# A change to a kernel

A Trainium2 kernel in raw Bass. Each change is traced through the code before it is run; then its result is given, and at the end why.

## The kernel

This version passes the check below. Parts that the changes do not touch are left out, as marked.

~~~python
from contextlib import ExitStack
import concourse.bass as bass
from concourse import mybir
F32 = mybir.dt.float32
F32R = mybir.dt.float32r
ALU = mybir.AluOpType
ACT = mybir.ActivationFunctionType
AX_X = mybir.AxisListType.X
P = 128
EPS = 1e-5
def cross_attention(nc, x, ctx, w_text, b_text, w_audio, b_audio, w_out, b_out,
                    g1, beta1, g2, beta2, g_out, beta_out, out):
    B, L, D = x.shape
    _, S, DA = ctx.shape
    H = w_text.shape[1]
    KD, KA, KH = D // P, DA // P, H // P
    SCALE = float(H) ** -0.5
    assert D == H == 4 * P and DA % P == 0 and S < P
    T = 2
    ROWS = T * P
    STEPS = B * L // ROWS
    PER_BATCH = L // ROWS
    BS = B * S
    KEYS = [(at, min(P, BS - at)) for at in range(0, BS, P)]
    SW = S + 3
    SC = S + 1
    X_AT, X_ROW = 16, D + 32
    B_AT = 512 - P - SW
    QUAD_AT, QUAD_W = B_AT + SW - 1, D + 2
    LIN_B, SCORE_B, NX_B = SW - 1, 0, S
    LIN_A, SCORE_A, NX_A = 0, 1, S + 1
    WIDTH = [SW + D] + [D - k * P + SW for k in range(1, KD)]
    OFFSET = [sum(WIDTH[:k]) for k in range(KD)]
    Y_AT = [OFFSET[0] + SW] + OFFSET[1:]
    COLS = sum(WIDTH)
    FEAT_AT = [OFFSET[0]] + [OFFSET[k] + D - k * P for k in range(1, KD)]
    SCORE_AT = [FEAT_AT[0] + SCORE_B] + [FEAT_AT[k] + SCORE_A for k in range(1, KD)]
    LIN_AT = [FEAT_AT[0] + LIN_B] + [FEAT_AT[k] + LIN_A for k in range(1, KD)]
    NX_AT = [FEAT_AT[0] + NX_B] + [FEAT_AT[k] + NX_A for k in range(1, KD)]
    with ExitStack() as stack:
        def sb(name, shape, dt=F32):
            return stack.enter_context(nc.sbuf_tensor(name, shape, dt))
        def sem(name):
            return stack.enter_context(nc.semaphore(name))
        psT = stack.enter_context(nc.psum_tensor("psT", [P, 512], F32))
        psY = stack.enter_context(nc.psum_tensor("psY", [P, T, 1024], F32))
        psE = stack.enter_context(nc.psum_tensor("psE", [P, 512], F32))
        psO = stack.enter_context(nc.psum_tensor("psO", [P, 512], F32))
        psD = stack.enter_context(nc.psum_tensor("psD", [P, 512], F32))
        B_BANK = (psY[:, 0, 0:512], psY[:, 1, 0:512])
        A_BANK = (psY[:, 0, 512:1024], psY[:, 1, 512:1024])
        ident = sb("ident", [P, P])
        proj_hi = sb("proj_hi", [P, B, COLS], F32R)
        proj_lo = sb("proj_lo", [P, B, COLS], F32R)
        val_hi = sb("val_hi", [P, B, H], F32R)
        val_lo = sb("val_lo", [P, B, H], F32R)
        score_c = sb("score_c", [P, B, SC])
        score_d = psD[:, 0:BS].rearrange("p (b s) -> p b s", b=B)
        floor = psD[:, BS:BS + 2 * T]
        gain = sb("gain", [P, H])
        shift = sb("shift", [P, H])
        neg_half = sb("neg_half", [P, 4])
# ... lines 63 to 67 left out
        sc_part = sb("sc_part", [P, T, SC])
        stat = sb("stat", [P, B, 2 * T])
        stat_eps = sb("stat_eps", [P, B, 2 * T])
        rstd = sb("rstd", [P, B, 2 * T])
        logits = sb("logits", [P, 2, T, S])
        neg_max = sb("neg_max", [P, B, T])
        prob = sb("prob", [P, 2, T, S])
        prob_sum = sb("prob_sum", [P, B, T])
        inv_sum = sb("inv_sum", [P, B, T])
        prob_hi = sb("prob_hi", [S, 2, T * P], F32R)
        prob_lo = sb("prob_lo", [S, 2, T * P], F32R)
        hid = sb("hid", [P, 2, T, H])
        shift2 = sb("shift2", [P, B, T])
        zs = sb("zs", [P, B, T, H])
        waste_dve = sb("waste_dve", [P, 4, H + 32], mybir.dt.bfloat16)
        waste_act = sb("waste_act", [P, 2, H], mybir.dt.bfloat16)
        VECS = (g1, g2, beta2, b_audio, beta1, b_text)
# ... lines 85 to 108 left out
        def borrow(where, n):
            used[where] += n
            assert used[where] <= room[where].shape[1]
            return room[where][:, used[where] - n:used[where]]
        values = borrow(0, B * H)
        vbuf = values[:, 0:len(KEYS) * H].rearrange("p (n h) -> p n h", n=len(KEYS))
# ... lines 115 to 121 left out
        diag = borrow(1, BS)
        assert len(KEYS) <= KA
        vb_hi = wa[:, 0:len(KEYS), :].bitcast(F32R)
        wt = xs_rows[:, 0:2, :, X_AT:X_AT + D].rearrange("p b t d -> p (b t) d")
        wo = xs_rows[:, 2:4, :, X_AT:X_AT + D].rearrange("p b t d -> p (b t) d")
        assert KH * D == B * H
        wtT_hi, wtT_lo = val_hi, val_lo
        wt_loaded = [sem(f"wt_loaded{k}") for k in range(KD)]
        wa_loaded = sem("wa_loaded")
        wo_loaded = [sem(f"wo_loaded{n}") for n in range(2)]
        ctx_loaded, vec_loaded = sem("ctx_loaded"), sem("vec_loaded")
        bt_loaded, bo_loaded = sem("bt_loaded"), sem("bo_loaded")
        gs_loaded, t_copied = sem("gs_loaded"), sem("t_copied")
# ... lines 135 to 148 left out
        wo_hi_ready, wo_ready, val_placed = sem("wo_hi_ready"), sem("wo_ready"), sem("val_placed")
        vsum_ready, vmean_ready = sem("vsum_ready"), sem("vmean_ready")
        val_psum, val_ready, val_hi_ready, val_lo_ready = sem("val_psum"), sem("val_ready"), sem("val_hi_ready"), sem("val_lo_ready")
# ... lines 152 to 154 left out
        W_BANK = (psT[:], B_BANK[0], psD[:], psO[:])
        V_BANK = (A_BANK[0], A_BANK[1], B_BANK[1], psE[:])
        VAL_BANK = (psT[:], B_BANK[0], A_BANK[1])
        KSQ = (kSq0, A_BANK[1][:, 0:BS], B_BANK[1][:, 0:BS], psE[:, 0:BS])
        M_BANK = (B_BANK[0], A_BANK[0], psO[:], A_BANK[1])
        C_BANK, D_BANK = psE[:], psD[:]
# ... lines 161 to 166 left out
        rstd_ready = sem("rstd_ready")
        logits_ready = sem("logits_ready")
        max_ready = sem("max_ready")
        prob_ready = sem("prob_ready")
        inv_ready, probT_psum = sem("inv_ready"), sem("probT_psum")
        prob_hi_ready, prob_lo_ready = sem("prob_hi_ready"), sem("prob_lo_ready")
        mix_psum, hid_ready, sq_ready = sem("mix_psum"), sem("hid_ready"), sem("sq_ready")
        shift2_ready = sem("shift2_ready")
        z_ready, zg_ready, out_ready = sem("z_ready"), sem("zg_ready"), sem("out_ready")
        LAST = STEPS - 1
        GAIN_P, SHIFT_P, MIX_P = psT[:], B_BANK[0], A_BANK[1]
        gain_p_ready, shift_p_ready, early_gain, gained_ready, out_tail = sem("gain_p_ready"), sem("shift_p_ready"), sem("early_gain"), sem("gained_ready"), sem("out_tail")
        SEGMENTS = sum(1 for at, w in KEYS for q in range(B) if max(q * S, at) < min((q + 1) * S, at + w))
        f32 = lambda ap: ap.bitcast(F32)
        def pipeline(eng, body, first):
            for b in range(1, B):
                body(b, 0, lambda lag, b=b: b - lag >= 0)
            for k in range(1, first):
                for b in range(B):
                    body(b, k, lambda lag, s=k * B + b: s - lag >= 0)
            with eng.Fori(first, STEPS // B) as i:
                for b in range(B):
                    body(b, i, lambda lag: True)
            body(0, STEPS // B, lambda lag: lag > 0)
        assert T == 2 and B == 4
        def wait_if_positive(eng, s, per, i, const):
            value = per * B * i + const
            if isinstance(i, int) and value <= 0:
                return
            eng.wait_ge(s, value)
        block = stack.enter_context(nc.Block())
        @block.sync
        def _(sp):
            wt_rows = w_text.rearrange("(k p) h -> p k h", p=P)
            for k in range(2):
                sp.dma_start(wt[:, k, :], wt_rows[:, k, :]).then_inc(wt_loaded[k], 16)
            sp.dma_start(cx, ctx.rearrange("b s d -> s b d")).then_inc(ctx_loaded, 16)
            for k in range(2, KD):
                sp.dma_start(wt[:, k, :], wt_rows[:, k, :]).then_inc(wt_loaded[k], 16)
            sp.dma_start(wa[:], w_audio.rearrange("(k p) h -> p k h", p=P)).then_inc(wa_loaded, 16)
            wo_rows = w_out.rearrange("(k p) h -> p k h", p=P)
            sp.wait_ge(wt_loaded[2], 16)
            for n in range(2):
                sp.dma_start(wo[:, 2 * n:2 * n + 2, :], wo_rows[:, 2 * n:2 * n + 2, :]).then_inc(wo_loaded[n], 16)
            def copy_gram(k):
                at, n = Y_AT[k], D - k * P
                for buf, made in ((proj_hi, g_hi), (proj_lo, g_lo)):
                    sp.wait_ge(made, k + 1)
                    one = f32(buf[:, 0:1, at:at + n])
                    sp.dma_start(f32(buf[:, 1:B, at:at + n]), one.to_broadcast([P, B - 1, n])).then_inc(t_copied, 16)
            def body(b, i, live):
                if live(0):
                    if isinstance(i, int) and i == 0:
                        if b == 0:
                            sp.wait_ge(wtT_psum, KH)
                            sp.wait_ge(lin_ready, 2)
                        if b == 1:
                            copy_gram(0)
                            sp.wait_ge(lin_ready, KD)
                        if b == 2:
                            for k in range(1, KD):
                                copy_gram(k)
                            sp.wait_ge(wo_ready, KH)
                    for t in range(T):
                        wait_if_positive(sp, hid_ready, T, i, T * (b - B) + t + 1)
                        src = x[b, bass.ds(i * ROWS, ROWS), :].rearrange("(p t) d -> p t d", t=T)[:, t, :]
                        sp.dma_start(xs[:, b, t, :], src).then_inc(x_loaded[b][t], 16)
                if isinstance(i, int) and (i, b) == (0, B - 1):
                    sp.wait_ge(m_psum, KD)
                    for n, (at, w) in enumerate(KEYS):
                        for made, src, dst in ((val_hi_ready, f32(vb_hi), val_hi), (val_lo_ready, vbuf, val_lo)):
                            sp.wait_ge(made, n + 1)
                            for q in range(B):
                                lo, hi = max(q * S, at), min((q + 1) * S, at + w)
                                if lo < hi:
                                    sp.dma_start(f32(dst[lo - q * S:hi - q * S, q, :]), src[lo - at:hi - at, n, :]).then_inc(val_placed, 16)
                if live(6):
                    q, j = (b - 6) % B, i + (b - 6) // B
                    wait_if_positive(sp, out_ready, T, i, T * (b - 6) + T)
                    dst = out[q, bass.ds(j * ROWS, ROWS), :].rearrange("(p t) d -> p t d", t=T)
                    sp.dma_start(dst, zs[:, q, :, :]).then_inc(out_stored[q], 16)
            for b in range(B):
                body(b, 0, lambda lag, b=b: b - lag >= 0)
# ... lines 250 to 256 left out
            for q, t, done, count in ((LAST - 2, 0, out_ready, T * (LAST - 2) + 1), (LAST - 1, 0, out_tail, 1),
                                      (LAST - 1, 1, out_tail, 2), (LAST, 0, out_tail, 3),
                                      (LAST - 2, 1, out_ready, T * (LAST - 2) + 2), (LAST, 1, out_tail, 4)):
                sp.wait_ge(done, count)
                dst = out[q % B, bass.ds(q // B * ROWS, ROWS), :].rearrange("(p t) d -> p t d", t=T)[:, t, :]
                sp.dma_start(dst, zs[:, q % B, t, :]).then_inc(out_stored[q % B], 16)
            for b in range(B):
                sp.wait_ge(out_stored[b], 16 * (PER_BATCH + (1 if b >= B - 3 else 0)))
        @block.gpsimd
        def _(pool):
            nc.gpsimd.memset(ident[:], 1.0).then_inc(pool_own, 1)
            nc.gpsimd.memset(mean_of, 1.0 / H).then_inc(ones_ready, 1)
            nc.gpsimd.memset(ones, 1.0).then_inc(ones_ready, 1)
# ... lines 270 to 285 left out
            def keys_lo(k):
                pool.wait_ge(vT_ready, k + 1)
                pool.wait_ge(vT_hi_ready, k + 1)
                nc.gpsimd.tensor_tensor(vT_lo[:, k, :], vT[:, k, :], f32(vT_hi[:, k, :]), ALU.subtract).then_inc(vT_lo_ready, 1)
            def out_lo(k):
                pool.wait_ge(wo_hi_ready, k + 1)
                nc.gpsimd.tensor_tensor(wo_lo[:, k, :], wo[:, k, :], f32(wo_hi[:, k, :]), ALU.subtract).then_inc(wo_ready, 1)
            keys_lo(0)
            out_lo(0)
# ... lines 295 to 315 left out
            def gain_of(b, i, t, lag):
                q = (b - lag) % B
                wait_if_positive(pool, z_ready, T, i, T * (b - lag) + t + 1)
                nc.gpsimd.tensor_tensor(zs[:, q, t, :], zs[:, q, t, :], gain[:], ALU.mult).then_inc(zg_ready, 1)
            def shift_of(b, i, t, lag):
                q = (b - lag) % B
                wait_if_positive(pool, zg_ready, T, i, T * (b - lag) + t + 1)
                nc.gpsimd.tensor_tensor(zs[:, q, t, :], zs[:, q, t, :], shift[:], ALU.add).then_inc(out_ready, 1)
            def body(b, i, live):
                if live(2) or live(4):
                    wait_if_positive(pool, stat_ready, 1, i, b - 1)
                    nc.gpsimd.tensor_tensor(rstd[:, b, :], stat_eps[:, b, :], neg_half[:], ALU.pow).then_inc(rstd_ready, 1)
                if live(4):
                    q = (b - 4) % B
                    wait_if_positive(pool, rstd_ready, 1, i, b - 1)
                    nc.gpsimd.tensor_tensor(shift2[:, q, :], sc[:, q, :, S], rstd[:, b, T:2 * T], ALU.mult).then_inc(shift2_ready, 1)
                if live(5):
                    gain_of(b, i, 1, 5)
                    shift_of(b, i, 1, 5)
                if isinstance(i, int) and i == STEPS // B:
                    pool.wait_ge(early_gain, 1)
                    nc.gpsimd.tensor_tensor(zs[:, b, 0, :], zs[:, b, 0, :], shift[:], ALU.add).then_inc(out_ready, 1)
                elif live(4):
                    gain_of(b, i, 0, 4)
                    shift_of(b, i, 0, 4)
            pipeline(pool, body, 2)
            def root(n, q, at, w):
                pool.wait_ge(stat_ready, n)
                nc.gpsimd.tensor_tensor(rstd[:, q, at:at + w], stat_eps[:, q, at:at + w], neg_half[:, 0:w], ALU.pow).then_inc(rstd_ready, 1)
            def mean_shift(n, j):
                pool.wait_ge(rstd_ready, n)
                nc.gpsimd.tensor_tensor(shift2[:, j % B, :], sc[:, j % B, :, S], rstd[:, j % B, T:2 * T], ALU.mult).then_inc(shift2_ready, 1)
            root(STEPS, (LAST + 2) % B, 0, 2 * T)
            mean_shift(STEPS, LAST - 2)
            def late_gain(j, t):
                pool.wait_ge(z_ready, T * j + t + 1)
                nc.gpsimd.tensor_tensor(zs[:, j % B, t, :], zs[:, j % B, t, :], gain[:], ALU.mult).then_inc(zg_ready, 1)
            def late_shift(j, t):
                pool.wait_ge(zg_ready, T * j + t)
                nc.gpsimd.tensor_tensor(zs[:, j % B, t, :], zs[:, j % B, t, :], shift[:], ALU.add).then_inc(out_ready, 1)
# ... lines 356 to 364 left out
        def _(act):
# ... lines 366 to 369 left out
            def load_row(row, v, loaded):
                act.dma_start(row[:], v.rearrange("(a h) -> a h", a=1).to_broadcast([P, H])).then_inc(loaded, 16)
            def text_sum(n, k):
                act.wait_ge(wt_loaded[k], 16)
                act.wait_ge(act_own, n + 1)
                nc.scalar.activation(waste_act[:, 0, :], wt[:, k, :], ACT.Copy, scale=-1.0 / H,
                                     accum_out=sums[:, k:k + 1]).then_inc(act_own, 1)
            def audio(k):
                act.wait_ge(vT_psum, k + 1)
                for dst, made in ((vT, vT_ready), (vT_hi, vT_hi_ready)):
                    nc.scalar.activation(dst[:, k, :], V_BANK[k][:, 0:BS], ACT.Identity,
                                         bias=vec_cols[:, 3 * KH + k:3 * KH + k + 1]).then_inc(made, 1)
            nc.scalar.activation(mean_r, mean_of, ACT.Copy).then_inc(mean_r_ready, 1)
            def out_hi(n):
                act.wait_ge(wo_loaded[n], 16)
                for k in (2 * n, 2 * n + 1):
                    nc.scalar.activation(wo_hi[:, k, :], wo[:, k, :], ACT.Copy).then_inc(wo_hi_ready, 1)
# ... lines 387 to 405 left out
            def t_hi(k):
                act.wait_ge(g_psum, k + 1)
                for at, n, skip in ((Y_AT[k], P, 0), (Y_AT[k] + P, D - (k + 1) * P, P))[:KD - k]:
                    last = nc.scalar.activation(proj_hi[:, 0, at:at + n], W_BANK[k][:, skip:skip + n], ACT.Copy,
                                                scale=1.0 if skip == 0 else 2.0)
                last.then_inc(g_hi, 1)
# ... lines 412 to 418 left out
            def value_hi(n):
                w = KEYS[n][1]
                act.wait_ge(vmean_ready, n + 1)
                nc.scalar.activation(vb_hi[0:w, n, :], vbuf[0:w, n, :], ACT.Identity, bias=vmean[0:w, 1, n:n + 1]).then_inc(val_hi_ready, 1)
            for k in range(KH):
                act.wait_ge(kn_ready, k + 1)
                nc.scalar.activation(kT[:, k, :], kT[:, k, :], ACT.Identity,
                                     bias=vec_cols[:, 2 * KH + k:2 * KH + k + 1]).then_inc(kT_ready, 1)
                if k >= 1:
                    act.wait_ge(kT_ready, k)
                    nc.scalar.activation(kg_hi[:, k - 1, :], kT[:, k - 1, :], ACT.Copy, scale=g1s[:, k - 1:k]).then_inc(kg_hi_ready, 1)
            act.wait_ge(kT_ready, KH)
            nc.scalar.activation(kg_hi[:, KH - 1, :], kT[:, KH - 1, :], ACT.Copy, scale=g1s[:, KH - 1:KH]).then_inc(kg_hi_ready, 1)
            def hi_part(b, i, t):
                wait_if_positive(act, xT_psum, T, i, T * b + t + 1)
                wait_if_positive(act, proj_psum, T, i, T * (b - 2) + t + 1)
                nc.scalar.activation(x_hi[:, b % 2, t, :], psT[:], ACT.Copy).then_inc(x_hi_ready, 1)
            hi_part(0, 0, 0)
            act.wait_ge(cd_rows_psum, 1)
            nc.scalar.activation(cd_rows[:], C_BANK[0:2, 0:BS], ACT.Copy).then_inc(cd_rows_ready, 1)
            hi_part(0, 0, 1)
            for k in range(KD):
                act.wait_ge(m_psum, k + 1)
                nc.scalar.activation(proj_hi[:, :, SCORE_AT[k]:SCORE_AT[k] + S],
                                     M_BANK[k][:, 0:BS].rearrange("p (b s) -> p b s", b=B), ACT.Copy).then_inc(m_hi, 1)
                if k < len(KEYS):
                    value_hi(k)
            def square(b, i, t):
                q = (b - 3) % B
                wait_if_positive(act, hid_ready, T, i, T * (b - 3) + t + 1)
                wait_if_positive(act, sq_ready, T, i, T * (b - 4) + t + 1)
                nc.scalar.activation(waste_act[:, t, :], hid[:, (b - 3) % 2, t, :], ACT.Square,
                                     bias=sc[:, q, t, S:S + 1],
                                     accum_out=stat[:, (b + 1) % B, T + t:T + t + 1]).then_inc(sq_ready, 1)
            def normalise(b, i, t):
                q = (b - 4) % B
                wait_if_positive(act, shift2_ready, 1, i, b - 3)
                stored = i + (b - 4) // B
                if t == 0 and (not isinstance(stored, int) or stored > 0):
                    act.wait_ge(out_stored[q], 16 * stored)
                nc.scalar.activation(zs[:, q, t, :], hid[:, b % 2, t, :], ACT.Identity,
                                     bias=shift2[:, q, t:t + 1], scale=rstd[:, b, T + t:T + t + 1]).then_inc(z_ready, 1)
            def exponentials(b, i):
                q = (b - 2) % B
                wait_if_positive(act, max_ready, 1, i, b - 1)
                wait_if_positive(act, probT_psum, 1, i, b - 3)
                for t in range(T):
                    nc.scalar.activation(prob[:, b % 2, t, :], logits[:, b % 2, t, :], ACT.Exp,
                                         bias=neg_max[:, q, t:t + 1],
                                         accum_out=prob_sum[:, q, t:t + 1]).then_inc(prob_ready, 1)
            def prob_round(b, i):
                wait_if_positive(act, probT_psum, 1, i, b - 1)
                wait_if_positive(act, mix_psum, T, i, T * (b - 4) + T)
                nc.scalar.activation(prob_hi[:, b % 2, :], psE[0:S, 0:T * P], ACT.Copy).then_inc(prob_hi_ready, 1)
            def body(b, i, live):
                if live(0):
                    hi_part(b, i, 0)
                else:
                    params(GAIN_P, gain, x_lo_ready, T * STEPS, gain_p_ready)
                if live(3):
                    square(b, i, 0)
                if live(4):
                    normalise(b, i, 0)
                if live(2):
                    exponentials(b, i)
                if live(0):
                    hi_part(b, i, 1)
                if live(2):
                    prob_round(b, i)
                if live(3):
                    square(b, i, 1)
                if live(4):
                    normalise(b, i, 1)
            def params(where, row, freed, count, made):
                act.wait_ge(freed, count)
                nc.scalar.activation(where, row[:], ACT.Copy).then_inc(made, 1)
            pipeline(act, body, 1)
            END = STEPS // B
            params(SHIFT_P, shift, quad_ready, T * LAST + 1, shift_p_ready)
            normalise(1, END, 0)
            exponentials(1, END)
            prob_round(1, END)
            square(1, END, 0)
            square(1, END, 1)
            normalise(1, END, 1)
            for t in range(T):
                square(2, END, t)
        @block.vector
        def _(dve):
            own = [0]
            def link(ins):
                own[0] += 1
                ins.then_inc(dve_own, 1)
                dve.wait_ge(dve_own, own[0])
            def centre_text(n):
                k = 2 * n
                dve.wait_ge(wt_loaded[k], 16)
                link(nc.vector.reduce_sum(sums[:, 8 + k:9 + k], wt[:, k, :], axis=AX_X))
                link(nc.vector.tensor_scalar(sums[:, k:k + 1], sums[:, 8 + k:9 + k], -1.0 / H, None, ALU.mult))
                nc.vector.tensor_scalar(wt[:, k, :], wt[:, k, :], sums[:, k:k + 1], None, ALU.add).then_inc(wc_ready, 1)
                dve.wait_ge(act_own, n + 2)
                nc.vector.tensor_scalar(wt[:, k + 1, :], wt[:, k + 1, :], sums[:, k + 1:k + 2], None, ALU.add).then_inc(wc_ready, 1)
            centre_text(0)
            centre_text(1)
            dve.wait_ge(vec_psum, 1)
            nc.vector.tensor_copy(vec_cols[:], psE[:, 0:len(VECS) * KH]).then_inc(vec_ready, 1)
            for k in range(KH):
                dve.wait_ge(wtT_hi_ready, k + 1)
                nc.vector.tensor_tensor(wtT_lo[:, k, :], W_BANK[k], f32(wtT_hi[:, k, :]), ALU.subtract).then_inc(wtT_lo_ready, 1)
            dve.wait_ge(bt_loaded, 16)
            link(nc.vector.reduce_sum(sums[:, 4:5], bt_rows[:], axis=AX_X))
            link(nc.vector.tensor_scalar(sums[:, 5:6], sums[:, 4:5], -1.0 / H, None, ALU.mult))
            nc.vector.tensor_scalar(bt_rows[:], bt_rows[:], sums[:, 5:6], None, ALU.add).then_inc(bc_ready, 1)
            dve.wait_ge(vec_ready, 1)
            nc.vector.scalar_tensor_tensor(cd_cols[:, :, 0], vec_cols[:, 5 * KH:6 * KH], sums[:, 5:6], g1s, ALU.add, ALU.mult).then_inc(cd_cols_ready, 1)
            nc.vector.tensor_scalar(cd_cols[:, :, 1], vec_cols[:, 4 * KH:5 * KH], SCALE, None, ALU.mult).then_inc(cd_cols_ready, 1)
            def linear(k):
                nc.vector.tensor_tensor_reduce(out=waste_dve[:, k, 0:H], in0=wt[:, k, :], in1=bt_rows[:], scale=2.0, scalar=0.0,
                                               op0=ALU.mult, op1=ALU.add, accum_out=lin[:, k:k + 1]).then_inc(lin_ready, 1)
# ... lines 538 to 541 left out
            def t_lo(k):
                dve.wait_ge(g_hi, k + 1)
                for at, n, skip in ((Y_AT[k], P, 0), (Y_AT[k] + P, D - (k + 1) * P, P))[:KD - k]:
                    last = nc.vector.scalar_tensor_tensor(proj_lo[:, 0, at:at + n], W_BANK[k][:, skip:skip + n],
                                                          1.0 if skip == 0 else 2.0, f32(proj_hi[:, 0, at:at + n]),
                                                          ALU.mult, ALU.subtract)
                last.then_inc(g_lo, 1)
            def lo_part(b, i, t):
                wait_if_positive(dve, x_hi_ready, T, i, T * b + t + 1)
                nc.vector.tensor_tensor(x_lo[:, b % 2, t, :], psT[:], f32(x_hi[:, b % 2, t, :]),
                                        ALU.subtract).then_inc(x_lo_ready, 1)
            dve.wait_ge(mean_psum, 1)
            for k in range(KH):
                nc.vector.tensor_tensor(kT[:, k, :], vT[:, k, :], A_BANK[0][:, 0:BS], ALU.subtract).then_inc(kc_ready, 1)
            t_lo(0)
            for k in range(1, KH):
                dve.wait_ge(ksq_ready, k + 1)
                if k > 1:
                    dve.wait_ge(ksqsum_ready, k - 1)
                nc.vector.tensor_tensor(kSqSum, kSq0 if k == 1 else kSqSum, KSQ[k], ALU.add).then_inc(ksqsum_ready, 1)
            link(nc.vector.memset(kvar[:], 1.0))
            t_lo(1)
# ... lines 564 to 580 left out
            def value(n):
                w = KEYS[n][1]
                dve.wait_ge(val_psum, n + 1)
                nc.vector.tensor_tensor_reduce(out=vbuf[0:w, n, :], in0=VAL_BANK[n][0:w, :], in1=bo_rows[0:w, :], scale=1.0, scalar=0.0,
                                               op0=ALU.add, op1=ALU.add, accum_out=vmean[0:w, 0, n:n + 1]).then_inc(val_ready, 1)
                dve.wait_ge(val_ready, n + 1)
                nc.vector.tensor_scalar(vmean[0:w, 1, n:n + 1], vmean[0:w, 0, n:n + 1], -1.0 / H, None, ALU.mult).then_inc(vmean_ready, 1)
            def value_lo(n):
                w = KEYS[n][1]
                dve.wait_ge(val_hi_ready, n + 1)
                nc.vector.scalar_tensor_tensor(vbuf[0:w, n, :].bitcast(F32R), vbuf[0:w, n, :], vmean[0:w, 1, n:n + 1],
                                               f32(vb_hi[0:w, n, :]), ALU.add, ALU.subtract).then_inc(val_lo_ready, 1)
# ... lines 593 to 599 left out
            for k in range(KH):
                dve.wait_ge(kg_hi_ready, k + 1)
                nc.vector.scalar_tensor_tensor(kg_lo[:, k, :], kT[:, k, :], g1s[:, k:k + 1], f32(kg_hi[:, k, :]),
                                               ALU.mult, ALU.subtract).then_inc(kg_lo_ready, 1)
            value(2)
            lo_part(0, 0, 0)
            lo_part(0, 0, 1)
            dve.wait_ge(dve_own, own[0])
            for k in range(KD):
                dve.wait_ge(m_hi, k + 1)
                dst = slice(SCORE_AT[k], SCORE_AT[k] + S)
                nc.vector.tensor_tensor(proj_lo[:, :, dst], M_BANK[k][:, 0:BS].rearrange("p (b s) -> p b s", b=B),
                                        f32(proj_hi[:, :, dst]), ALU.subtract).then_inc(m_lo, 1)
                if k == 0:
                    dve.wait_ge(cd_psum, 1)
                    nc.vector.tensor_copy(score_c[:, :, 0:S], C_BANK[:, 0:BS].rearrange("p (b s) -> p b s", b=B)).then_inc(cd_ready, 1)
                    dve.wait_ge(cd_psum, 2)
                    link(nc.vector.memset(floor, H * EPS))
# ... lines 618 to 620 left out
            def part_of_scores(b, i, t):
                q = (b - 1) % B
                wait_if_positive(dve, projB_psum, T, i, T * (b - 1) + t + 1)
                nc.vector.tensor_tensor(sc_part[:, t, :], psY[:, t, B_AT:B_AT + SC], score_c[:, q, :], ALU.add).then_inc(part_ready, 1)
            def scores_and_quad(b, i, t):
                q = (b - 1) % B
                wait_if_positive(dve, proj_psum, T, i, T * (b - 1) + t + 1)
                wait_if_positive(dve, part_ready, T, i, T * (b - 1) + t + 1)
                at = 512 + D - P + SCORE_A
                nc.vector.tensor_tensor(sc[:, q, t, :], psY[:, t, at:at + SC], sc_part[:, t, :], ALU.add).then_inc(sc_ready, 1)
                nc.vector.tensor_tensor_reduce(out=waste_dve[:, t, 0:QUAD_W], in0=psY[:, t, QUAD_AT:QUAD_AT + QUAD_W],
                                               in1=xs_rows[:, q, t, X_AT - 1:X_AT + D + 1], scale=1.0, scalar=sums[:, 6:7],
                                               op0=ALU.mult, op1=ALU.add,
                                               accum_out=stat[:, (b + 1) % B, t:t + 1]).then_inc(quad_ready, 1)
            def guard(b, i, live):
                if live(2):
                    wait_if_positive(dve, quad_ready, T, i, T * (b - 2) + T)
                wait_if_positive(dve, sq_ready, T, i, T * (b - 4) + T)
                nc.vector.scalar_tensor_tensor(stat_eps[:, b, :], stat[:, b, :], H * EPS, floor, ALU.add, ALU.max).then_inc(stat_ready, 1)
            def residual(b, i, t, mixed=None):
                q = (b - 3) % B
                wait_if_positive(dve, mix_psum, T, i, T * (b - 3) + t + 1)
                wait_if_positive(dve, inv_ready, 1, i, b - 2)
                wait_if_positive(dve, z_ready, T, i, T * (b - 5) + t + 1)
                nc.vector.scalar_tensor_tensor(hid[:, (b - 3) % 2, t, :], psO[:] if mixed is None else mixed, inv_sum[:, q, t:t + 1],
                                               xs[:, q, t, :], ALU.mult, ALU.add).then_inc(hid_ready, 1)
            def shifted_logits(b, i):
                q = (b - 2) % B
                wait_if_positive(dve, rstd_ready, 1, i, b - 1)
                wait_if_positive(dve, sc_ready, T, i, T * (b - 2) + T)
                wait_if_positive(dve, prob_ready, T, i, T * (b - 4) + T)
                for t in range(T):
                    nc.vector.scalar_tensor_tensor(logits[:, b % 2, t, :], sc[:, q, t, 0:S], rstd[:, b, t:t + 1],
                                                   score_d[:, q, :], ALU.mult, ALU.add).then_inc(logits_ready, 1)
                wait_if_positive(dve, logits_ready, T, i, T * (b - 2) + T)
                nc.vector.reduce_max(neg_max[:, q, :], logits[:, b % 2, :, :], axis=AX_X, negate=True).then_inc(max_ready, 1)
            def inverse_sum(b, i):
                q = (b - 2) % B
                wait_if_positive(dve, prob_ready, T, i, T * (b - 2) + T)
                nc.vector.reciprocal(inv_sum[:, q, :], prob_sum[:, q, :]).then_inc(inv_ready, 1)
            def prob_rest(b, i):
                wait_if_positive(dve, prob_hi_ready, 1, i, b - 1)
                nc.vector.tensor_tensor(prob_lo[:, b % 2, :], psE[0:S, 0:T * P], f32(prob_hi[:, b % 2, :]),
                                        ALU.subtract).then_inc(prob_lo_ready, 1)
            def body(b, i, live):
                if live(2) or live(4):
                    guard(b, i, live)
                if live(3):
                    residual(b, i, 0)
                if live(0):
                    lo_part(b, i, 0)
                if live(2):
                    shifted_logits(b, i)
                if live(1):
                    part_of_scores(b, i, 0)
                    scores_and_quad(b, i, 0)
                if live(3):
                    residual(b, i, 1)
                if live(0):
                    lo_part(b, i, 1)
                if live(2):
                    inverse_sum(b, i)
                    if not live(0):
                        dve.wait_ge(gain_p_ready, 1)
                        wait_if_positive(dve, z_ready, T, i, T * (b - 4) + 1)
                        nc.vector.tensor_tensor(zs[:, b, 0, :], zs[:, b, 0, :], GAIN_P, ALU.mult).then_inc(early_gain, 1)
                    prob_rest(b, i)
                if live(1):
                    part_of_scores(b, i, 1)
                    scores_and_quad(b, i, 1)
            def gained(j, t):
                q = j % B
                dve.wait_ge(hid_ready, T * j + t + 1)
                dve.wait_ge(out_stored[q], 16 * (PER_BATCH - 1))
                nc.vector.scalar_tensor_tensor(zs[:, q, t, :], hid[:, j % 2, t, :], sc[:, q, t, S:S + 1], GAIN_P,
                                               ALU.add, ALU.mult).then_inc(gained_ready, 1)
            def scaled(j, t, roots, gains):
                q = j % B
                dve.wait_ge(shift_p_ready, 1)
                dve.wait_ge(rstd_ready, roots)
                dve.wait_ge(gained_ready, gains)
                nc.vector.scalar_tensor_tensor(zs[:, q, t, :], zs[:, q, t, :], rstd[:, q, T + t:T + t + 1], SHIFT_P,
                                               ALU.mult, ALU.add).then_inc(out_tail, 1)
            def late_guard(j, at, w, squares):
                dve.wait_ge(sq_ready, squares)
                nc.vector.scalar_tensor_tensor(stat_eps[:, j % B, at:at + w], stat[:, j % B, at:at + w], H * EPS, floor[:, 0:w],
                                               ALU.add, ALU.max).then_inc(stat_ready, 1)
            pipeline(dve, body, 2)
            END = STEPS // B
# ... lines 710 to 728 left out
        def _(pe):
            def parts3(a_hi, a_lo, b_hi, b_lo):
                return (a_hi, b_hi), (a_hi, b_lo), (a_lo, b_hi)
            def keep_busy(count, bank):
                for n in range(count):
                    nc.tensor.matmul(bank[:, 0:P], ident[:], ident[:], start=True, stop=True)
            def text_transposes(j):
                pe.wait_ge(wc_ready, j + 1)
                for k in range(KH):
                    last = nc.tensor.transpose(W_BANK[k][:, j * P:(j + 1) * P], wt[:, j, k * P:(k + 1) * P], ident[:])
                    if j == KD - 1:
                        last.then_inc(wtT_psum, 1)
            def audio_product(k):
                for j in range(KA):
                    last = nc.tensor.matmul(V_BANK[k][:, 0:BS], wa[:, j, k * P:(k + 1) * P], cxT[:, j, :],
                                            start=(j == 0), stop=(j == KA - 1))
                last.then_inc(vT_psum, 1)
# ... lines 746 to 768 left out
            def gram(k):
                passes = [(h, a, w) for h in range(KH) for a, w in parts3(wtT_hi, wtT_lo, wtT_hi, wtT_lo)]
                for n, (h, a, w) in enumerate(passes):
                    last = nc.tensor.matmul(W_BANK[k][:, 0:D - k * P], a[:, h, k * P:(k + 1) * P], w[:, h, k * P:D],
                                            start=(n == 0), stop=(n == len(passes) - 1))
                last.then_inc(g_psum, 1)
# ... lines 775 to 790 left out
            def values_product(n):
                at, keys = KEYS[n]
                passes = [(h, a, w) for h in range(KH) for a, w in parts3(vT_hi, vT_lo, wo_hi, wo_lo)]
                for m, (h, a, w) in enumerate(passes):
                    last = nc.tensor.matmul(VAL_BANK[n][0:keys, :], a[:, h, at:at + keys], w[:, h, :],
                                            start=(m == 0), stop=(m == len(passes) - 1))
                last.then_inc(val_psum, 1)
            def key_scales():
                pe.wait_ge(diag_ready, 1)
                for at, w in KEYS:
                    last = nc.tensor.matmul(A_BANK[0][:, at:at + w], ones[0:w, :], diag[0:w, at:at + w], start=True, stop=True)
                last.then_inc(krows_psum, 1)
# ... lines 803 to 810 left out
            def transpose_x(b, i, t):
                pe.wait_ge(x_loaded[b][t], 16 * (i + 1))
                wait_if_positive(pe, x_lo_ready, T, i, T * b + t)
                for k in range(KD):
                    last = nc.tensor.transpose(psT[:, k * P:(k + 1) * P], xs[:, b, t, k * P:(k + 1) * P], ident[:])
                last.then_inc(xT_psum, 1)
# ... lines 817 to 824 left out
            def score_weights(k):
                passes = [(h, a, w) for h in range(KH) for a, w in parts3(wtT_hi, wtT_lo, kg_hi, kg_lo)]
                for n, (h, a, w) in enumerate(passes):
                    if k == 0 and n % 3 == 0:
                        pe.wait_ge(kg_lo_ready, h + 1)
                    last = nc.tensor.matmul(M_BANK[k][:, 0:BS], a[:, h, k * P:(k + 1) * P], w[:, h, :],
                                            start=(n == 0), stop=(n == len(passes) - 1))
                last.then_inc(m_psum, 1)
# ... lines 833 to 836 left out
            pe.wait_ge(cd_rows_ready, 1)
            nc.tensor.matmul(C_BANK[:, 0:BS], pick[:, 0, :], cd_rows[:], start=True, stop=True).then_inc(cd_psum, 1)
            nc.tensor.matmul(D_BANK[:, 0:BS], pick[:, 1, :], cd_rows[:], start=True, stop=True).then_inc(cd_psum, 1)
            pe.wait_ge(val_ready, len(KEYS))
            for k in range(1, KD):
                score_weights(k)
            pe.wait_ge(lin_lo_ready, KD)
            PASSES = [(a, w, k) for k in (1, 0, 2, 3) for a, w in parts3(x_hi, x_lo, proj_hi, proj_lo)]
            def transpose_prob(b, i):
                wait_if_positive(pe, prob_ready, T, i, T * (b - 2) + T)
                wait_if_positive(pe, prob_lo_ready, 1, i, b - 2)
                for t in range(T):
                    last = nc.tensor.transpose(psE[0:S, t * P:(t + 1) * P], prob[:, b % 2, t, :], ident[:])
                last.then_inc(probT_psum, 1)
            def project(b, i, t, between=None):
                q, par = (b - 1) % B, (b - 1) % 2
                if isinstance(i, int) and (i, b, t) == (0, 2, 0):
                    pe.wait_ge(t_copied, 2 * 16 * KD)
                wait_if_positive(pe, x_lo_ready, T, i, T * (b - 1) + t + 1)
                wait_if_positive(pe, quad_ready, T, i, T * (b - 2) + t + 1)
                first = isinstance(i, int) and (i, b, t) == (0, 1, 0)
                if first:
                    pe.wait_ge(m_lo, 1)
                for n, (part, w) in enumerate(parts3(x_hi, x_lo, proj_hi, proj_lo)):
                    last = nc.tensor.matmul(psY[:, t, B_AT:512], part[:, par, t, 0:P], w[:, q, 0:SW + P],
                                            start=(n == 0), stop=(n == 2))
                last.then_inc(projB_psum, 1)
                for n, (part, w, k) in enumerate(PASSES):
                    if first and n % 3 == 0:
                        pe.wait_ge(m_lo, k + 1)
                    if n == 3 and between is not None:
                        between(b, i)
                    at, n0 = (SW + P, D - P) if k == 0 else (OFFSET[k], WIDTH[k])
                    to = 512 + max(k - 1, 0) * P
                    last = nc.tensor.matmul(psY[:, t, to:to + n0], part[:, par, t, k * P:(k + 1) * P],
                                            w[:, q, at:at + n0], start=(n == 0), stop=(n == len(PASSES) - 1))
                last.then_inc(proj_psum, 1)
            def mix(b, i, t, lag, mixed=None):
                q = (b - lag) % B
                wait_if_positive(pe, prob_lo_ready, 1, i, b - lag + 1)
                if isinstance(i, int) and (i, b, t) == (0, 2, 0):
                    pe.wait_ge(val_placed, 2 * 16 * SEGMENTS)
                if mixed is None:
                    wait_if_positive(pe, hid_ready, T, i, T * (b - lag) + t)
                for n, (pr, v) in enumerate(((prob_hi, val_hi), (prob_hi, val_lo), (prob_lo, val_hi))):
                    last = nc.tensor.matmul(psO[:] if mixed is None else mixed, pr[:, (b - lag) % 2, t * P:(t + 1) * P], v[0:S, q, :],
                                            start=(n == 0), stop=(n == 2))
                last.then_inc(mix_psum, 1)
            def body(b, i, live):
                if live(0):
                    transpose_x(b, i, 0)
                if live(1):
                    project(b, i, 0)
                if live(3):
                    mix(b, i, 1, 3)
                if live(0):
                    transpose_x(b, i, 1)
                if live(1):
                    project(b, i, 1, transpose_prob if live(2) else None)
                if live(2):
                    mix(b, i, 0, 2)
            pipeline(pe, body, 1)
            END = STEPS // B
# ... lines 900 to 906 left out
_PRE = "L0_xattn_"
_INS = ["x", "ctx_768"] + [_PRE + n for n in ("W_text", "b_text", "W_audio", "b_audio", "W_out", "b_out",
                                              "g1", "beta1", "g2", "beta2", "g_out", "beta_out")]
def kernel(**inputs):
# ... lines 911 to 916 left out
    for name in _INS:
        a = _np.ascontiguousarray(inputs[name])
        arrays[f"in_{name}_dram"] = a
        args.append(nc.dram_tensor(f"in_{name}_dram", a.shape, _mybir.dt.from_np(a.dtype), kind="ExternalInput").ap())
    shape = inputs["x"].shape
    args.append(nc.dram_tensor("out_dram", shape, _mybir.dt.float32, kind="ExternalOutput").ap())
# ... lines 923 to 926 left out
~~~

## The check

Each version is built for the chip and then run in the instruction-level simulator with its race detector on. The run must end, and the outputs must be finite and agree with the reference within bounds. A version can fail by a data race, a semaphore race, a deadlock, NaN or inf, wrong values, a read of memory that it has not written, or a refusal by the build. The simulator fills memory that was never written with NaN and refuses most reads of bytes that still belong to an earlier tile. The race detector takes semaphore waits and drains, with what follows from them, as order. Queue order serves between TensorE's matmuls and transposes, except in the row-tile case below; on another engine it does not order a compute instruction's write after an earlier compute instruction's read, whatever the distance. It also counts as data races, when nothing orders them, two engines on one PSUM bank and 32-partition quadrant, reads included; two matmuls from different row tiles of one tiling mode into one bank and quadrant; and two Pool instructions in which different Q7 cores both read or both write the same 16 partitions, the cores being counted from each operand's start partition. A wait on an engine's compute instruction covers its earlier compute instructions. Most reads of SBUF or PSUM bytes last written under another tensor's name are refused, padding included.

## Change 1, to the kernel above

~~~diff
--- before.py
+++ after.py
@@ -52,8 +52,8 @@
         ident = sb("ident", [P, P])
         proj_hi = sb("proj_hi", [P, B, COLS], F32R)
         proj_lo = sb("proj_lo", [P, B, COLS], F32R)
-        val_hi = sb("val_hi", [P, B, H], F32R)
-        val_lo = sb("val_lo", [P, B, H], F32R)
+        val_a = sb("val_a", [P, B, H], F32R)
+        val_b = sb("val_b", [P, B, H], F32R)
         score_c = sb("score_c", [P, B, SC])
         score_d = psD[:, 0:BS].rearrange("p (b s) -> p b s", b=B)
         floor = psD[:, BS:BS + 2 * T]
@@ -71,11 +71,13 @@
         rstd = sb("rstd", [P, B, 2 * T])
         logits = sb("logits", [P, 2, T, S])
         neg_max = sb("neg_max", [P, B, T])
-        prob = sb("prob", [P, 2, T, S])
+        S_A = P - S
+        S_B = S - S_A
+        prob = psD[:, BS + 2 * T:BS + 2 * T + T * S].rearrange("p (t s) -> p t s", t=T)
+        parts = sb("parts", [P, T, 2 * S], F32R)
         prob_sum = sb("prob_sum", [P, B, T])
         inv_sum = sb("inv_sum", [P, B, T])
-        prob_hi = sb("prob_hi", [S, 2, T * P], F32R)
-        prob_lo = sb("prob_lo", [S, 2, T * P], F32R)
+        parts_t = sb("parts_t", [P, 2, T, 2, P], F32R)
         hid = sb("hid", [P, 2, T, H])
         shift2 = sb("shift2", [P, B, T])
         zs = sb("zs", [P, B, T, H])
@@ -125,7 +127,7 @@
         wt = xs_rows[:, 0:2, :, X_AT:X_AT + D].rearrange("p b t d -> p (b t) d")
         wo = xs_rows[:, 2:4, :, X_AT:X_AT + D].rearrange("p b t d -> p (b t) d")
         assert KH * D == B * H
-        wtT_hi, wtT_lo = val_hi, val_lo
+        wtT_hi, wtT_lo = val_a, val_b
         wt_loaded = [sem(f"wt_loaded{k}") for k in range(KD)]
         wa_loaded = sem("wa_loaded")
         wo_loaded = [sem(f"wo_loaded{n}") for n in range(2)]
@@ -170,13 +172,22 @@
         prob_ready = sem("prob_ready")
         inv_ready, probT_psum = sem("inv_ready"), sem("probT_psum")
         prob_hi_ready, prob_lo_ready = sem("prob_hi_ready"), sem("prob_lo_ready")
+        parts_t_ready = sem("parts_t_ready")
         mix_psum, hid_ready, sq_ready = sem("mix_psum"), sem("hid_ready"), sem("sq_ready")
         shift2_ready = sem("shift2_ready")
         z_ready, zg_ready, out_ready = sem("z_ready"), sem("zg_ready"), sem("out_ready")
         LAST = STEPS - 1
         GAIN_P, SHIFT_P, MIX_P = psT[:], B_BANK[0], A_BANK[1]
         gain_p_ready, shift_p_ready, early_gain, gained_ready, out_tail = sem("gain_p_ready"), sem("shift_p_ready"), sem("early_gain"), sem("gained_ready"), sem("out_tail")
-        SEGMENTS = sum(1 for at, w in KEYS for q in range(B) if max(q * S, at) < min((q + 1) * S, at + w))
+        PLACES = ((True, val_a, 0, 0, S), (True, val_a, S, 0, S_A), (True, val_b, 0, S_A, S), (False, val_b, S_B, 0, S))
+        def segments(n):
+            at, w = KEYS[n]
+            for high, dst, row, first, last in PLACES:
+                for q in range(B):
+                    lo, hi = max(q * S + first, at), min(q * S + last, at + w)
+                    if lo < hi:
+                        yield high, dst, q, row + lo - q * S - first, lo - at, hi - lo
+        SEGMENTS = sum(1 for n in range(len(KEYS)) for _ in segments(n))
         f32 = lambda ap: ap.bitcast(F32)
         def pipeline(eng, body, first):
             for b in range(1, B):
@@ -233,13 +244,12 @@
                         sp.dma_start(xs[:, b, t, :], src).then_inc(x_loaded[b][t], 16)
                 if isinstance(i, int) and (i, b) == (0, B - 1):
                     sp.wait_ge(m_psum, KD)
-                    for n, (at, w) in enumerate(KEYS):
-                        for made, src, dst in ((val_hi_ready, f32(vb_hi), val_hi), (val_lo_ready, vbuf, val_lo)):
-                            sp.wait_ge(made, n + 1)
-                            for q in range(B):
-                                lo, hi = max(q * S, at), min((q + 1) * S, at + w)
-                                if lo < hi:
-                                    sp.dma_start(f32(dst[lo - q * S:hi - q * S, q, :]), src[lo - at:hi - at, n, :]).then_inc(val_placed, 16)
+                    for n in range(len(KEYS)):
+                        sp.wait_ge(val_hi_ready, n + 1)
+                        sp.wait_ge(val_lo_ready, n + 1)
+                        for high, dst, q, row, at, w in segments(n):
+                            src = f32(vb_hi) if high else vbuf
+                            sp.dma_start(f32(dst[row:row + w, q, :]), src[at:at + w, n, :]).then_inc(val_placed, 16)
                 if live(6):
                     q, j = (b - 6) % B, i + (b - 6) // B
                     wait_if_positive(sp, out_ready, T, i, T * (b - 6) + T)
@@ -461,15 +471,19 @@
             def exponentials(b, i):
                 q = (b - 2) % B
                 wait_if_positive(act, max_ready, 1, i, b - 1)
-                wait_if_positive(act, probT_psum, 1, i, b - 3)
+                wait_if_positive(act, prob_lo_ready, 1, i, b - 2)
                 for t in range(T):
-                    nc.scalar.activation(prob[:, b % 2, t, :], logits[:, b % 2, t, :], ACT.Exp,
+                    nc.scalar.activation(prob[:, t, :], logits[:, b % 2, t, :], ACT.Exp,
                                          bias=neg_max[:, q, t:t + 1],
                                          accum_out=prob_sum[:, q, t:t + 1]).then_inc(prob_ready, 1)
             def prob_round(b, i):
+                wait_if_positive(act, prob_ready, T, i, T * (b - 2) + T)
+                wait_if_positive(act, probT_psum, 1, i, b - 2)
+                nc.scalar.activation(parts[:, :, S_B:S_B + S], prob, ACT.Copy).then_inc(prob_hi_ready, 1)
+            def parts_out(b, i):
                 wait_if_positive(act, probT_psum, 1, i, b - 1)
                 wait_if_positive(act, mix_psum, T, i, T * (b - 4) + T)
-                nc.scalar.activation(prob_hi[:, b % 2, :], psE[0:S, 0:T * P], ACT.Copy).then_inc(prob_hi_ready, 1)
+                nc.scalar.activation(parts_t[:, b % 2, :, :, :].rearrange("p t h r -> p (t h r)"), psE[:], ACT.Copy).then_inc(parts_t_ready, 1)
             def body(b, i, live):
                 if live(0):
                     hi_part(b, i, 0)
@@ -481,10 +495,11 @@
                     normalise(b, i, 0)
                 if live(2):
                     exponentials(b, i)
+                    prob_round(b, i)
                 if live(0):
                     hi_part(b, i, 1)
                 if live(2):
-                    prob_round(b, i)
+                    parts_out(b, i)
                 if live(3):
                     square(b, i, 1)
                 if live(4):
@@ -498,6 +513,7 @@
             normalise(1, END, 0)
             exponentials(1, END)
             prob_round(1, END)
+            parts_out(1, END)
             square(1, END, 0)
             square(1, END, 1)
             normalise(1, END, 1)
@@ -660,7 +676,8 @@
                 nc.vector.reciprocal(inv_sum[:, q, :], prob_sum[:, q, :]).then_inc(inv_ready, 1)
             def prob_rest(b, i):
                 wait_if_positive(dve, prob_hi_ready, 1, i, b - 1)
-                nc.vector.tensor_tensor(prob_lo[:, b % 2, :], psE[0:S, 0:T * P], f32(prob_hi[:, b % 2, :]),
+                nc.vector.tensor_tensor(parts[:, :, S_B + S:2 * S], prob[:, :, 0:S_A], f32(parts[:, :, S_B:S_B + S_A]), ALU.subtract)
+                nc.vector.tensor_tensor(parts[:, :, 0:S_B], prob[:, :, S_A:S], f32(parts[:, :, S_B + S_A:S_B + S]),
                                         ALU.subtract).then_inc(prob_lo_ready, 1)
             def body(b, i, live):
                 if live(2) or live(4):
@@ -674,6 +691,8 @@
                 if live(1):
                     part_of_scores(b, i, 0)
                     scores_and_quad(b, i, 0)
+                if live(2):
+                    prob_rest(b, i)
                 if live(3):
                     residual(b, i, 1)
                 if live(0):
@@ -684,7 +703,6 @@
                         dve.wait_ge(gain_p_ready, 1)
                         wait_if_positive(dve, z_ready, T, i, T * (b - 4) + 1)
                         nc.vector.tensor_tensor(zs[:, b, 0, :], zs[:, b, 0, :], GAIN_P, ALU.mult).then_inc(early_gain, 1)
-                    prob_rest(b, i)
                 if live(1):
                     part_of_scores(b, i, 1)
                     scores_and_quad(b, i, 1)
@@ -843,10 +861,11 @@
             pe.wait_ge(lin_lo_ready, KD)
             PASSES = [(a, w, k) for k in (1, 0, 2, 3) for a, w in parts3(x_hi, x_lo, proj_hi, proj_lo)]
             def transpose_prob(b, i):
-                wait_if_positive(pe, prob_ready, T, i, T * (b - 2) + T)
-                wait_if_positive(pe, prob_lo_ready, 1, i, b - 2)
+                wait_if_positive(pe, prob_lo_ready, 1, i, b - 1)
+                wait_if_positive(pe, parts_t_ready, 1, i, b - 2)
                 for t in range(T):
-                    last = nc.tensor.transpose(psE[0:S, t * P:(t + 1) * P], prob[:, b % 2, t, :], ident[:])
+                    nc.tensor.transpose(psE[:, 2 * t * P:(2 * t + 1) * P], f32(parts[:, t, S_B:2 * S]), ident[:])
+                    last = nc.tensor.transpose(psE[:, (2 * t + 1) * P:(2 * t + 2) * P], f32(parts[:, t, 0:P]), ident[:])
                 last.then_inc(probT_psum, 1)
             def project(b, i, t, between=None):
                 q, par = (b - 1) % B, (b - 1) % 2
@@ -873,14 +892,14 @@
                 last.then_inc(proj_psum, 1)
             def mix(b, i, t, lag, mixed=None):
                 q = (b - lag) % B
-                wait_if_positive(pe, prob_lo_ready, 1, i, b - lag + 1)
+                wait_if_positive(pe, parts_t_ready, 1, i, b - lag + 1)
                 if isinstance(i, int) and (i, b, t) == (0, 2, 0):
-                    pe.wait_ge(val_placed, 2 * 16 * SEGMENTS)
+                    pe.wait_ge(val_placed, 16 * SEGMENTS)
                 if mixed is None:
                     wait_if_positive(pe, hid_ready, T, i, T * (b - lag) + t)
-                for n, (pr, v) in enumerate(((prob_hi, val_hi), (prob_hi, val_lo), (prob_lo, val_hi))):
-                    last = nc.tensor.matmul(psO[:] if mixed is None else mixed, pr[:, (b - lag) % 2, t * P:(t + 1) * P], v[0:S, q, :],
-                                            start=(n == 0), stop=(n == 2))
+                for n, (v, rows) in enumerate(((val_a, P), (val_b, S + S_B))):
+                    last = nc.tensor.matmul(psO[:] if mixed is None else mixed, parts_t[0:rows, (b - lag) % 2, t, n, :], v[0:rows, q, :],
+                                            start=(n == 0), stop=(n == 1))
                 last.then_inc(mix_psum, 1)
             def body(b, i, live):
                 if live(0):
~~~

### Trace

1. The diff, in order:
- `val_hi`, `val_lo` become `val_a`, `val_b`, same shape; `wtT_hi`, `wtT_lo` alias them.
- `prob` moves to psD, columns from `BS + 2T`, one buffer. New `parts` [P,T,2S]; new `parts_t` [P,2,T,2,P] replaces `prob_hi`, `prob_lo`.
- New semaphore `parts_t_ready`; `PLACES`, `segments`, a new `SEGMENTS`.
- SP placement DMAs follow `segments(n)`.
- ACT: `exponentials` waits on `prob_lo_ready`; `prob_round` writes `parts`; `parts_out` copies psE to `parts_t`; body and tail calls are added.
- DVE: `prob_rest` becomes two subtractions and moves before `residual(b, i, 1)`.
- PE: `transpose_prob` makes four full transposes; `mix` makes two matmuls; the `val_placed` count changes.

2. Shapes. `VAL_BANK` has three entries and `value(2)` exists, so BS lies in 257..384. S is not printed; S=77 serves as the example: BS=308, S_A=51, S_B=26. In psD, `prob` takes columns 312..465, inside 512. In general 6S+4 ≤ 512 asks S ≤ 84. If S were 85 to 96 the slice would run past psD's 512 columns. The name `ctx_768` gives no S, and input shapes are not printed. This stays a small doubt.

3. Layout of `parts`: columns 0..25 hold the low part of keys 51..76; 26..102 the high part of keys 0..76; 103..153 the low part of keys 0..50. `S_B:2*S` has width 128, and `0:P` is 128 of 154. Both subtractions have equal widths on both sides (51 and 26). Every column is written before the transpose, so the unused rows 103..127 of the second block are finite too.

4. Do the stacked rows pair correctly? `val_a` rows 0..76 hold high values (with high probabilities), and rows 77..127 hold high values of keys 0..50 (with low). `val_b` rows 0..25 hold high values of keys 51..76 (with low), and rows 26..102 hold low values (with high). This is hi·hi + lo·hi + hi·lo, the old three products. Contraction is over 128 and 103 rows from partition 0. Both operands are F32R, written by ACT or by placement of rounded data.

5. Placement. For q=1, second entry: keys 77..127, `row + lo - q*S - first` = 77+77-77-0 = 77, width 51, ending at row 128. For q=1, third entry: lo=128, hi=154, n=1, row 0, width 26. Destinations are disjoint, and the four entries fill rows 0..127 and 0..102. Each yield makes one DMA with 16, and `SEGMENTS` counts the same yields, so `16 * SEGMENTS` is the full total with no partial completion taken. `m_psum` at KD covers the last PE reads of `wtT_*`. SP now waits for both ready counts before the DMAs; ACT's `value_hi` does not wait on placement. The `value_lo` calls are left out.

6. New operands. ACT writes fp32 `prob` to PSUM, which the Trainium skill allows for 4-byte types. Each DVE subtraction has one PSUM input and one SBUF input. Transposes read fp32 views from SBUF and fill psE 128 columns at a time, 512 in all. `parts_out` flattens 2·2·128 = 512, matching psE. SBUF: 1232+4096 bytes leave, 1232+4096 bytes arrive, so the total is unchanged.

7. Does the psD bank collide? The Trainium skill says two engines on one bank and quadrant collide even when both read or use other columns. DVE touches psD in `guard` (floor), `shifted_logits` (score_d) and `prob_rest`. At step s, `exponentials` waits on `max_ready` s-1, incremented after `guard` and `shifted_logits` of that step. ACT then writes and reads `prob`. DVE between those points runs `part_of_scores` and `scores_and_quad`, which touch psY only. `prob_rest` waits on `prob_hi_ready` s-1, after ACT's last psD access. `guard` of s+1 follows it. This closes for s=2, a middle step and body(0, STEPS//B). PE's D_BANK matmul is before `cd_psum` 2, on which DVE waited.

8. Is the single `prob` buffer safe? `exponentials` at step 5 waits for `prob_lo_ready` 3, the `prob_rest` of step 4; that one had waited for ACT's own read, so ACT's write after its read is also ordered. At step 2 the value is 0 and nothing earlier exists. `prob_round` waits `prob_ready` T*(s-2)+T before reading what ACT just wrote.

9. `parts`: at step 5 `prob_round` waits `probT_psum` 3, the transposes of step 4, and those waited for DVE's writes. DVE's write in step 5 follows through `prob_hi_ready`. The first subtraction has no increment, but a wait on the second covers it. `transpose_prob` waits `prob_lo_ready` s-1, thus both halves.

10. psE and `parts_t`: PE overwrites psE after `parts_t_ready` s-2, so ACT's copy is done; DVE no longer reads psE in the loop. `parts_out` at step 5 waits `mix_psum` 2·1+2=4, covering j=1, the earlier user of slot 1. `mix` waits `parts_t_ready` j+1, reached at step j+2. Slot (b-lag)%2 agrees with b%2 at writing, both parities of j.

11. Does earlier `prob_rest` make a cycle? DVE needs ACT's `prob_round`; before it ACT has `square(b,i,0)`, served by `residual(b,i,0)`, and `normalise`, served by Pool after `guard`. `prob_round` needs this step's `exponentials` and last step's transposes. PE reaches `transpose_prob` inside `project(b,i,1)`, whose waits are on last step; `transpose_x(b,i,1)` needs `lo_part(b,i,0)`, already before. ACT's `parts_out` follows `hi_part(b,i,1)`, served by that transpose. `residual(b,i,1)` needs `mix` t=1, placed before. `scores_and_quad(b,i,1)` needs project 1, whose transposes need `prob_rest`, now earlier; in the old place it also stood before this but after `lo_part(b,i,1)`. No cycle.

12. The final body: `prob_rest` comes before `early_gain`, and PE still passes `transpose_prob`. The tail on ACT reads `exponentials(1, END)`, `prob_round`, `parts_out`, then the squares. DVE's tail and PE's last lines are left out. Now `transpose_prob(1, END)` needs DVE's `prob_rest`, which it did not before: were it placed ahead of a mix that DVE's residual awaits before `prob_rest`, a cycle would arise. A `late_guard` between `shifted_logits` and `prob_rest` would touch psD beside ACT. The late guards for LAST-1 and LAST wait on squares ACT issues after `parts_out`, so with `prob_rest` behind them they would hang, not merely race. Nothing printed shows either order.

13. Weighing: the printed loop closes on each count. The riskiest new access is ACT's write of `prob` into psD beside DVE's reads, closed by `wait_if_positive(act, max_ready, 1, i, b - 1)` and by the `prob_hi_ready` wait in `prob_rest`. What remains is the unseen tail, with a hang as the likelier trouble, and S above 84. The forecast is a pass.

Verdict before the run: it passes the check (chance of passing: 76 in 100).

### Result

The version passed the check.

## Why change 1 passed

A near version deadlocked:

~~~text
DeadlockException: Deadlock detected!
simulate(): machine quiescent with 21 timeline(s) still parked — deadlock:
  core 0 I-1034: parked on SemWait { wait: SyncWait { sync_type: semaphore, id: 201, ant_name: Some("mix_psum"), wait_mode: sem_ge_imm, wait_value: Some(1), wait_reg: None }, receive_overhead_ns: 11 }
  core 0 I-118: parked on SemWait { wait: SyncWait { sync_type: semaphore, id: 202, ant_name: Some("hid_ready"), wait_mode: sem_ge_imm, wait_value: Some(1), wait_reg: None }, receive_overhead_ns: 0 }
[cut]
~~~

From that version to this one:

~~~diff
--- before.py
+++ after.py
@@ -895,5 +895,5 @@
                 wait_if_positive(pe, parts_t_ready, 1, i, b - lag + 1)
                 if isinstance(i, int) and (i, b, t) == (0, 2, 0):
-                    pe.wait_ge(val_placed, 2 * 16 * SEGMENTS)
+                    pe.wait_ge(val_placed, 16 * SEGMENTS)
                 if mixed is None:
                     wait_if_positive(pe, hid_ready, T, i, T * (b - lag) + t)
~~~

The easiest place to break is the count PE awaits before its first `mix`. The passing kernel before the change issued two DMAs for each counted piece, one into `val_hi` and one into `val_lo`, so `2 * 16 * SEGMENTS` was exact. Now `segments(n)` walks all four `PLACES`, high and low together. `SEGMENTS` sums those yields, and SP issues one `.then_inc(val_placed, 16)` per yield. The semaphore therefore ends at `16 * SEGMENTS`, which is what `pe.wait_ge(val_placed, 16 * SEGMENTS)` asks.

The near version kept the factor 2 and asked for twice all the increments that exist. PE then stops in `mix(2, 0, 0, 2)`, so `mix_psum` stays at 0. The message shows I-1034 waiting for `mix_psum` 1, likely DVE's `residual(3, 0, 0)`, and I-118 waiting for `hid_ready` 1, which that residual would have given. The `val_placed` wait itself is not in the printed part, so its place as the root is likely from the message but follows from the code.

The rule comes from the code: a wait must not exceed the sum of its increments. The full sum is also needed, since the Trainium skill's page on DMA says only the full count means the data has landed.

The trace in hindsight. Step 5 decided it: each yield makes one DMA of 16 and `SEGMENTS` counts the same yields. For S=77, q=1, its rows recount correctly: row 77 with width 51, then row 0 with width 26. Steps 7 to 11 close the `prob`, `parts`, `psE` and `parts_t` reuse with correct counts. Step 2 left S open, and step 12 rested on the left-out DVE and PE tails. The pass settles for the checker that the `prob` slice fits psD, and that the tail neither hangs nor races on that bank as step 12 feared. It settles nothing about the chip, where this is not run.

To carry over. When a change moves the counting of DMAs into a generator that already covers both high and low parts, recount increments per counted item against the wait's multiplier, and drop a factor the new count has absorbed.
